# A change to a kernel

A Trainium2 kernel in Tile. Each change is traced through the code before it is run; then its result is given, and at the end why.

## The inputs

The reference program's inputs, by name, type and shape:

~~~text
x: float32 [64, 128, 256]
ctx_1024: float32 [64, 128, 256]
mask_BxSxS2_ik1: int32 [64, 128, 128]
L0_attn_W_attn: float32 [256, 768]
L0_attn_b_attn: float32 [768]
L0_attn_W_proj: float32 [256, 256]
L0_attn_b_proj: float32 [256]
L0_attn_bias_table: float32 [32, 16]
L0_xattn_Wq: float32 [256, 256]
L0_xattn_Wk: float32 [256, 256]
L0_xattn_Wv: float32 [256, 256]
L0_xattn_Wo: float32 [256, 256]
L0_ffn_w_gate: float32 [704, 256]
L0_ffn_w_up: float32 [704, 256]
L0_ffn_w_down: float32 [256, 704]
~~~

## The kernel

This version passes the check below. Lines that stand in the diff are not repeated here, as marked.

~~~python
import math
from contextlib import ExitStack
import concourse.bass as bass
import concourse.tile as tile
from concourse import mybir
# ... lines 6 to 12 stand in the diff
AX = mybir.AxisListType
# ... lines 14 to 160 stand in the diff
        for b in range(GB):
# ... lines 162 to 358 stand in the diff
                    kn = min(P, FF - kt * P)
# ... lines 360 to 409 stand in the diff
    hot = np.zeros((NBUCKET + 1, 255), np.float32)
    for j in range(255):
        d = j - 127
        if d < 0:
            hot[NBUCKET, j] = 1.0
            continue
        b = d
        if d >= max_exact:
            b = max_exact + int(math.log(d / max_exact) / math.log(128 / max_exact) * (NBUCKET - max_exact))
        hot[min(b, NBUCKET - 1), j] = 1.0
    both = np.zeros((NBUCKET + 1, 2, 256), np.float32)
# ... lines 421 to 462 stand in the diff
        "w_up": i["L0_ffn_w_up"],
        "w_down": i["L0_ffn_w_down"],
    }
def kernel(**inputs):
    import numpy as _np
    import concourse.bacc as _bacc
    from concourse.bass_utils import run_bass_kernel_spmd as _run
    nc = _bacc.Bacc("TRN2", target_bir_lowering=False, num_devices=1)
    arrays, args = {}, []
    for name, a in _layout({k: _np.asarray(v) for k, v in inputs.items()}).items():
        a = _np.ascontiguousarray(a)
        arrays[f"in_{name}_dram"] = a
        args.append(nc.dram_tensor(f"in_{name}_dram", a.shape, mybir.dt.from_np(a.dtype), kind="ExternalInput").ap())
    args.append(nc.dram_tensor("out_0_dram", (NB, T, C), F32, kind="ExternalOutput").ap())
    with tile.TileContext(nc) as tc:
        kernel_body(tc, *args)
    r = _run(nc, [arrays], core_ids=[0])
    return r.results[0]["out_0_dram"]
~~~

## The check

Each version is built for the chip and then run in the instruction-level simulator with its race detector on. The run must end, and the outputs must be finite and agree with the reference within bounds. A version can fail by a data race, a semaphore race, a deadlock, NaN or inf, wrong values, a read of memory that it has not written, or a refusal by the build. The simulator fills memory that was never written with NaN and refuses most reads of bytes that still belong to an earlier tile. Tile gives a tile its slot at its first write; tiles of one tag take their slots in the order in which the code first writes them, while other ready work may be reordered; a deadlock over slots is found when the kernel is built. The race detector takes semaphore waits and drains, with what follows from them, as order. Queue order serves between TensorE's matmuls and transposes, except in the row-tile case below; on another engine it does not order a compute instruction's write after an earlier compute instruction's read, whatever the distance. It also counts as data races, when nothing orders them, two engines on one PSUM bank and 32-partition quadrant, reads included; two matmuls from different row tiles of one tiling mode into one bank and quadrant; and two Pool instructions in which different Q7 cores both read or both write the same 16 partitions, the cores being counted from each operand's start partition. A wait on an engine's compute instruction covers its earlier compute instructions. Most reads of SBUF or PSUM bytes last written under another tensor's name are refused, padding included.

## Change 1, to the kernel above

~~~diff
--- before.py
+++ after.py
@@ -6,7 +6,9 @@
 from concourse.masks import make_identity
 from concourse._compat import with_exitstack
 F32 = mybir.dt.float32
+F32R = mybir.dt.float32r
 BF16 = mybir.dt.bfloat16
+F16 = mybir.dt.float16
 I32 = mybir.dt.int32
 AF = mybir.ActivationFunctionType
 ALU = mybir.AluOpType
@@ -14,147 +16,109 @@
 P = 128
 NB, T, C = 64, 128, 256
 H, DK = 16, 16
-NHG, NHR = 4, 4
 NBUCKET = 32
 FF = 704
 QB = 16
 GB = 2
 GT = GB * T
+NG = NB // GB
+HB = 4
 NEG = -(2.0**100)
 EPS = 1e-5
 BELOW_ONE = 1.0 - 2.0**-24
 ROUND_C = 1.5 * 2.0**22
 EXP_BITS = 0x7F800000
+LIFT = 12.0 * math.log(2.0)
 WB = 88
 NKD = 6
+NROW = 6 * DK
+NST = 4
 @with_exitstack
 def kernel_body(
     ctx: ExitStack,
     tc: tile.TileContext,
     x, cx, mask, wq1, wk1, wv1, bq1, bk1, bv1, wp1, bp1, table, onehot, flip,
-    wq2, wk2, kone, wv2, wo2, w_gate, w_up, w_down, out,
+    wq2, wk2, wv2, wo2, w_gate, w_up, w_down, out,
 ):
     nc = tc.nc
     PSUM = bass.MemoryType.PSUM
+    DRAM = bass.MemoryType.DRAM
     const = ctx.enter_context(tc.tile_pool(name="const", bufs=1))
-    ps_mm = ctx.enter_context(tc.tile_pool(name="ps_mm", bufs=4, space=PSUM))
+    ps_mm = ctx.enter_context(tc.tile_pool(name="ps_mm", bufs=3, space=PSUM))
     ps_sc = ctx.enter_context(tc.tile_pool(name="ps_sc", bufs=4, space=PSUM))
+    ps_y = ctx.enter_context(tc.tile_pool(name="ps_y", bufs=1, space=PSUM))
+    io = ctx.enter_context(tc.tile_pool(name="io", bufs=2))
+    act = ctx.enter_context(tc.tile_pool(name="act", bufs=2))
+    att = ctx.enter_context(tc.tile_pool(name="att", bufs=2))
+    ff = ctx.enter_context(tc.tile_pool(name="ff", bufs=1))
+    small = ctx.enter_context(tc.tile_pool(name="small", bufs=4))
+    dram = ctx.enter_context(tc.tile_pool(name="dram", bufs=4, space=DRAM))
     def mm_tile(name):
         return ps_mm.tile([P, 512], F32, tag="mm", name=name)
     ident = const.tile([P, P], F32, name="ident")
     make_identity(nc, ident)
     ident_b = const.tile([P, P], BF16, name="ident_b")
     nc.vector.tensor_copy(ident_b, ident)
-    eps_t = const.tile([P, 1], F32, name="eps_t")
-    nc.vector.memset(eps_t, EPS)
-    def load_w(src, name):
-        t = const.tile([P, src.shape[0] // P, src.shape[1]], F32, name=name)
-        nc.sync.dma_start(t, src.rearrange("(c p) n -> p c n", p=P))
-        return t
-    def load_rows(src, name):
-        t = const.tile([P, src.shape[1]], F32, name=name)
+    ident_r = const.tile([P, P], F32R, name="ident_r")
+    nc.vector.tensor_copy(ident_r, ident)
+    mhalf = const.tile([P, GB], F32, name="mhalf")
+    nc.vector.memset(mhalf, -0.5)
+    def split(dst_h, dst_l, src):
+        nc.scalar.copy(dst_h, src)
+        nc.vector.tensor_tensor(dst_l, src, dst_h.bitcast(F32), ALU.subtract)
+    def load_w(src, name, scale=None):
+        st = ff.tile([P, 2, C], F32, tag="hf", bufs=2, name=f"{name}_st")
+        nc.sync.dma_start(st, src.rearrange("(c p) n -> p c n", p=P))
+        if scale is not None:
+            nc.vector.tensor_scalar(st, st, scale, None, ALU.mult)
+        w = const.tile([P, 2, 2, C], F32R, name=name)
+        split(w[:, 0], w[:, 1], st)
+        return w
+    def load_rows(pool, src, name, **kw):
+        t = pool.tile([P, src.shape[1]], F32, name=name, **kw)
         nc.sync.dma_start(t, src.to_broadcast([P, src.shape[1]]))
         return t
     def load_flat(src, name):
         t = const.tile(list(src.shape), F32, name=name)
         nc.sync.dma_start(t, src)
         return t
-    wk2_sb, wv2_sb = load_w(wk2, "wk2_sb"), load_w(wv2, "wv2_sb")
-    wq1_sb, wk1_sb, wv1_sb = load_w(wq1, "wq1_sb"), load_w(wk1, "wk1_sb"), load_w(wv1, "wv1_sb")
-    wp1_sb = load_w(wp1, "wp1_sb")
-    wq2_sb, wo2_sb = load_w(wq2, "wq2_sb"), load_w(wo2, "wo2_sb")
-    bq1_sb, bk1_sb, kone_sb = load_flat(bq1, "bq1_sb"), load_flat(bk1, "bk1_sb"), load_flat(kone, "kone_sb")
-    bv1_sb, bp1_sb = load_rows(bv1, "bv1_sb"), load_rows(bp1, "bp1_sb")
-    NPAD = 3
-    pads = []
-    for i in range(NPAD):
-        t = const.tile([P, NHG, P], F32, name=f"pad{i}")
-        nc.gpsimd.memset(t, 0.0)
-        pads.append(t)
-    def fp4(pool, dst, src, rows, n, tag, nm):
+    bq1_sb, bk1_sb = load_flat(bq1, "bq1_sb"), load_flat(bk1, "bk1_sb")
+    nc.vector.tensor_scalar(bq1_sb, bq1_sb, 1.0 / math.sqrt(DK), None, ALU.mult)
+    bias_q = const.tile([P, H, T], BF16, name="bias_q")
+    bias_k = const.tile([P, 2, H, T], F32R, name="bias_k")
+    wgu = const.tile([P, 2, 2, 2, FF], F32R, name="wgu")
+    wd = const.tile([P, 2, NKD, C], F32R, name="wd")
+    bvp = const.tile([P, C], F32, name="bvp")
+    qst, kst = [], []
+    for i in range(NST):
+        qst.append(const.tile([P, H, T], BF16, name=f"qst{i}"))
+        kst.append(const.tile([P, H, T], BF16, name=f"kst{i}"))
+        nc.gpsimd.memset(kst[i][NROW : NROW + 2], 1.0)
+    def fp4(dst, src, rows, n, nm, half=False, exact=False):
         nb = n // QB
-        amax = pool.tile([P, nb], F32, tag=f"{tag}_amax", name=f"amax_{nm}")[:rows]
-        rec = pool.tile([P, nb], F32, tag=f"{tag}_rec", name=f"rec_{nm}")[:rows]
-        xn = pool.tile([P, n], F32, tag=f"{tag}_xn", name=f"xn_{nm}")[:rows]
-        st = pool.tile([P, n], F32, tag=f"{tag}_st", name=f"st_{nm}")[:rows]
+        amax = small.tile([P, FF // QB], F32, tag="amax", bufs=2, name=f"amax_{nm}")[:rows, :nb]
+        rec = small.tile([P, FF // QB], F32, tag="rec", bufs=2, name=f"rec_{nm}")[:rows, :nb]
+        xn = ff.tile([P, FF], F32, tag="xn", name=f"xn_{nm}")[:rows, :n]
+        st = ff.tile([P, FF], F32, tag="st", name=f"st_{nm}")[:rows, :n]
+        f = 0.5 if half else 1.0
         def blk(ap):
             return ap.rearrange("p (b k) -> p b k", k=QB)
         def bcast(ap):
             return ap.unsqueeze(2).to_broadcast([rows, nb, QB])
         nc.vector.tensor_reduce(amax, blk(src), AX.X, ALU.max, apply_absolute_value=True)
-        nc.vector.tensor_scalar(amax, amax, 1.0 / 6.0, 1e-12, ALU.mult, ALU.max)
+        nc.vector.tensor_scalar(amax, amax, f / 6.0, 1e-12, ALU.mult, ALU.max)
         nc.vector.reciprocal(rec, amax)
-        nc.vector.tensor_tensor(blk(xn), blk(src), bcast(rec), ALU.mult)
-        nc.vector.tensor_scalar(xn, xn, BELOW_ONE, None, ALU.mult)
-        nc.vector.tensor_scalar(xn.bitcast(I32), xn.bitcast(I32), 1, None, ALU.bitwise_or)
+        if exact:
+            nc.vector.tensor_tensor(blk(xn), blk(src), bcast(rec), ALU.mult)
+            nc.vector.tensor_scalar(xn, xn, BELOW_ONE, None, ALU.mult)
+            nc.vector.tensor_scalar(xn.bitcast(I32), xn.bitcast(I32), 1, None, ALU.bitwise_or)
+        else:
+            nc.vector.scalar_tensor_tensor(blk(xn), blk(src), f * BELOW_ONE, bcast(rec), ALU.mult, ALU.mult)
         nc.vector.tensor_scalar(st.bitcast(I32), xn.bitcast(I32), EXP_BITS, None, ALU.bitwise_and)
         nc.vector.tensor_scalar(st, st, 1.0, ROUND_C, ALU.max, ALU.mult)
         nc.vector.tensor_tensor(xn, xn, st, ALU.add)
         nc.gpsimd.tensor_tensor(xn, xn, st, ALU.subtract)
         nc.gpsimd.tensor_tensor(blk(dst), blk(xn), bcast(amax), ALU.mult)
-    wgu = const.tile([P, 2, 2, FF], F32, name="wgu")
-    wd = const.tile([P, NKD, C], F32, name="wd")
-    bias_q = const.tile([P, NHR, NHG, T], F32, name="bias_q")
-    bias_k = const.tile([P, NHR, NHG, T], F32, name="bias_k")
-    with tc.tile_pool(name="bprep", bufs=1) as bp, tc.tile_pool(
-        name="bdram", bufs=1, space=bass.MemoryType.DRAM
-    ) as bd:
-        tab_sb = bp.tile([NBUCKET + 1, H], F32, name="tab_sb")
-        nc.scalar.dma_start(tab_sb, table)
-        oh_sb = bp.tile([NBUCKET + 1, 2, 256], F32, name="oh_sb")
-        nc.scalar.dma_start(oh_sb, onehot)
-        flip_sb = bp.tile([P, P], F32, name="flip_sb")
-        nc.scalar.dma_start(flip_sb, flip)
-        line = mm_tile("line")
-        nc.tensor.matmul(line[:H, :], tab_sb, oh_sb.rearrange("b o j -> b (o j)"), start=True, stop=True)
-        line_sb = bp.tile([H, 2, 256], F32, name="line_sb")
-        nc.vector.tensor_copy(line_sb.rearrange("h o j -> h (o j)"), line[:H, :])
-        line_d = bd.tile([H, 2, 256], F32, name="line_d")
-        nc.sync.dma_start(line_d, line_sb)
-        for o, dst in ((0, bias_q), (1, bias_k)):
-            rev = bp.tile([P, NHR, NHG, T], F32, name=f"rev{o}")
-            for r in range(NHR):
-                src = bass.AP(
-                    tensor=line_d.tensor,
-                    offset=line_d.offset + r * 512 + o * 256,
-                    ap=[[1, P], [NHR * 512, NHG], [1, T]],
-                )
-                nc.sync.dma_start(rev[:, r], src)
-            for r in range(NHR):
-                fp = mm_tile(f"fl{o}{r}")
-                nc.tensor.matmul(fp, flip_sb, rev[:, r].rearrange("p g t -> p (g t)"), start=True, stop=True)
-                nc.scalar.copy(dst[:, r].rearrange("p g t -> p (g t)"), fp)
-    with tc.tile_pool(name="wprep", bufs=1) as wpool:
-        for m, src in ((0, w_gate), (1, w_up)):
-            wn = wpool.tile([P, 8, C], F32, tag="wn", name=f"wn{m}")
-            wf = wn.rearrange("p a k -> p (a k)")
-            nc.scalar.dma_start(wn[:WB], src.rearrange("(a p) k -> p a k", p=WB))
-            fp4(wpool, wf[:WB], wf[:WB], WB, 8 * C, "w", f"w{m}")
-            for a in range(8):
-                tp = mm_tile(f"wt{m}{a}")
-                for k in range(2):
-                    nc.tensor.transpose(tp[:, k * P : k * P + WB], wn[:WB, a, k * P : (k + 1) * P], ident[:WB, :WB])
-                nc.scalar.copy(
-                    wgu[:, :, m, a * WB : (a + 1) * WB],
-                    tp[:, : 2 * P].rearrange("p (k n) -> p k n", k=2)[:, :, :WB],
-                )
-        wn = wpool.tile([P, 2, FF], F32, tag="wn", name="wnd")
-        wf = wn.rearrange("p a k -> p (a k)")
-        nc.scalar.dma_start(wn, w_down.rearrange("(a p) k -> p a k", p=P))
-        fp4(wpool, wf, wf, P, 2 * FF, "w", "wd")
-        for kt in range(NKD):
-            kn = min(P, FF - kt * P)
-            tp = mm_tile(f"wdt{kt}")
-            for a in range(2):
-                nc.tensor.transpose(tp[:kn, a * P : (a + 1) * P], wn[:, a, kt * P : kt * P + kn], ident)
-            nc.scalar.copy(wd[:kn, kt, :], tp[:kn, :C])
-    io = ctx.enter_context(tc.tile_pool(name="io", bufs=2))
-    act = ctx.enter_context(tc.tile_pool(name="act", bufs=2))
-    qk = ctx.enter_context(tc.tile_pool(name="qk", bufs=3))
-    att = ctx.enter_context(tc.tile_pool(name="att", bufs=2))
-    ff = ctx.enter_context(tc.tile_pool(name="ff", bufs=2))
-    small = ctx.enter_context(tc.tile_pool(name="small", bufs=4))
-    n_pad = [0]
     def layernorm(src, nm):
         st = small.tile([P, GB, 6], F32, tag="bn", name=f"bn_{nm}")
         mv = small.tile([P, GB, 2], F32, tag="mv", name=f"mv_{nm}")
@@ -162,197 +126,288 @@
             nc.vector.bn_stats(st[:, b], src[:, b])
             nc.vector.bn_aggr(mv[:, b], st[:, b])
         rs = small.tile([P, GB], F32, tag="rs", name=f"rs_{nm}")
-        nc.scalar.activation(rs, mv[:, :, 1], AF.Sqrt, bias=eps_t)
-        nc.vector.reciprocal(rs, rs)
-        xn = act.tile([P, GB, C], F32, tag="xn", name=f"ln_{nm}")
-        for b in range(GB):
-            nc.vector.tensor_scalar(
-                xn[:, b], src[:, b], mv[:, b, 0:1], rs[:, b : b + 1], ALU.subtract, ALU.mult
+        nc.vector.tensor_scalar(rs, mv[:, :, 1], EPS, None, ALU.add)
+        nc.gpsimd.tensor_tensor(rs, rs, mhalf, ALU.pow)
+        ln = act.tile([P, GB, C], F32, tag="ln", name=f"ln_{nm}")
+        for b in range(GB):
+            nc.vector.tensor_scalar(ln[:, b], src[:, b], mv[:, b, 0:1], rs[:, b : b + 1], ALU.subtract, ALU.mult)
+        return ln
+    def transposed(src, nm):
+        tp = mm_tile(f"tp_{nm}").rearrange("p (c t) -> p c t", c=2)
+        for b in range(GB):
+            for c in range(2):
+                nc.tensor.transpose(tp[:, c, b * T : (b + 1) * T], src[:, b, c * P : (c + 1) * P], ident)
+        dst = act.tile([P, 2, 2, GT], F32R, tag="xT", name=f"xT_{nm}")
+        split(dst[:, 0], dst[:, 1], tp)
+        return dst
+    def dense(dst, lhs, rhs, nk=2):
+        n = 0
+        for i in range(nk):
+            for a, b in ((0, 0), (0, 1), (1, 0)):
+                nc.tensor.matmul(dst, lhs(a, i), rhs(b, i), start=(n == 0), stop=(n == 3 * nk - 1))
+                n += 1
+    def heads_t(srcT, w, nm, bias=None):
+        pp = mm_tile(f"pp_{nm}").rearrange("p (b t k) -> p b t k", b=GB, t=2)
+        for t in range(2):
+            dense(
+                pp[:, :, t],
+                lambda a, i: w[:, a, i, t * P : (t + 1) * P],
+                lambda a, i: srcT[:, a, i].rearrange("p (b k) -> p b k", b=GB),
             )
-        return xn
-    def transposed(src, tag, nm):
-        dst = act.tile([P, 2, GT], F32, tag=tag, name=f"tr_{nm}")
-        for c in range(2):
-            tp = mm_tile(f"tp_{nm}_{c}")
-            for b in range(GB):
-                nc.tensor.transpose(tp[:, b * T : (b + 1) * T], src[:, b, c * P : (c + 1) * P], ident)
-            nc.scalar.copy(dst[:, c], tp[:, :GT])
+        parts = act.tile([P, GB, 3, 2, T], BF16, tag="parts", name=f"parts_{nm}")
+        rest = act.tile([P, GB, 2, T], F32, tag="rest", bufs=1, name=f"rest_{nm}")
+        hi, mi, lo = (parts[:, :, a].rearrange("p b t k -> p b (t k)") for a in range(3))
+        rest_f = rest.rearrange("p b t k -> p b (t k)")
+        if bias is None:
+            pf = pp.rearrange("p b t k -> p b (t k)")
+            nc.scalar.copy(hi, pf)
+            nc.vector.tensor_tensor(rest_f, pf, hi, ALU.subtract)
+        else:
+            for t in range(2):
+                nc.scalar.activation(parts[:, :, 0, t], pp[:, :, t], AF.Identity, bias=bias[:, t : t + 1])
+                nc.vector.scalar_tensor_tensor(
+                    rest[:, :, t], pp[:, :, t], bias[:, t : t + 1], parts[:, :, 0, t], ALU.add, ALU.subtract
+                )
+        nc.scalar.copy(mi, rest_f)
+        nc.gpsimd.tensor_tensor(lo, rest_f, mi, ALU.subtract)
+        dd = dram.tile([GB, 3, C, T], BF16, tag="dd", name=f"dd_{nm}", bufs=8)
+        for b in range(GB):
+            nc.sync.dma_start(
+                dd[b].rearrange("a (t p) k -> p (a t) k", p=P), parts[:, b].rearrange("p a t k -> p (a t) k")
+            )
+        return dd
+    def values(srcT, w, nm):
+        dst = act.tile([P, GB, H, 3 * DK + 1], BF16, tag="v", bufs=3, name=f"v_{nm}")
+        nc.gpsimd.memset(dst[:, :, :, 3 * DK :], 1.0)
+        for b in range(GB):
+            vp = mm_tile(f"vp_{nm}_{b}")[:, :C]
+            dense(vp, lambda a, i: srcT[:, a, i, b * T : (b + 1) * T], lambda a, i: w[:, a, i])
+            v3 = vp.rearrange("p (h d) -> p h d", d=DK)
+            lo, hi, mi = (dst[:, b, :, i * DK : (i + 1) * DK] for i in range(3))
+            rest = act.tile([P, H, DK], F32, tag="vrest", bufs=1, name=f"vrest_{nm}_{b}")
+            nc.scalar.copy(hi, v3)
+            nc.vector.tensor_tensor(rest, v3, hi, ALU.subtract)
+            nc.scalar.copy(mi, rest)
+            nc.gpsimd.tensor_tensor(lo, rest, mi, ALU.subtract)
         return dst
-    def heads_t(srcT, w, tag, nm, bias=None, scale=None):
-        dst = qk.tile([P, NHG, GT], F32, tag=tag, name=f"{tag}_{nm}")
-        for g in range(NHG):
-            pp = mm_tile(f"pp_{tag}_{nm}_{g}")[:, :GT]
-            for c in range(2):
-                nc.tensor.matmul(pp, w[:, c, g * P : (g + 1) * P], srcT[:, c], start=(c == 0), stop=(c == 1))
-            if bias is None:
-                nc.scalar.mul(dst[:, g], pp, scale)
-            elif scale is None:
-                nc.scalar.activation(dst[:, g], pp, AF.Identity, bias=bias[:, g : g + 1])
-            else:
-                nc.vector.tensor_scalar(dst[:, g], pp, bias[:, g : g + 1], scale, ALU.add, ALU.mult)
-        return dst
-    def values(srcT, w, nm, bias=None):
-        dst = qk.tile([P, GB, H, DK + 1], F32, tag="v", name=f"v_{nm}")
-        nc.gpsimd.memset(dst[:, :, :, DK : DK + 1], 1.0)
-        for b in range(GB):
-            vp = mm_tile(f"vp_{nm}_{b}")
-            for c in range(2):
-                nc.tensor.matmul(vp[:, :C], srcT[:, c, b * T : (b + 1) * T], w[:, c], start=(c == 0), stop=(c == 1))
-            v3 = vp[:, :C].rearrange("p (h d) -> p h d", d=DK)
-            if bias is None:
-                nc.scalar.copy(dst[:, b, :, :DK], v3)
-            else:
-                nc.vector.tensor_tensor(
-                    dst[:, b, :, :DK], v3, bias.rearrange("p (h d) -> p h d", d=DK), ALU.add
+    n_unit = [0]
+    class Attention:
+        def __init__(self, b, dq, dk, v, w, resid, nm, nmask=None):
+            self.b, self.v, self.nm, self.nmask, self.w, self.resid = b, v, nm, nmask, w, resid
+            self.q, self.k = qst[n_unit[0] % NST], kst[n_unit[0] % NST]
+            n_unit[0] += 1
+            qd = dq[b].rearrange("a (d h) k -> (a d) (h k)", h=H)
+            kd = dk[b].rearrange("a (d h) k -> (a d) (h k)", h=H)
+            row = 0
+            for n in (3, 2, 1):
+                nc.sync.dma_start(self.q[row : row + n * DK].rearrange("r h k -> r (h k)"), qd[: n * DK])
+                row += n * DK
+            row = 0
+            for a in (0, 0, 0, 1, 1, 2):
+                nc.sync.dma_start(
+                    self.k[row : row + DK].rearrange("r h k -> r (h k)"), kd[a * DK : (a + 1) * DK]
                 )
-        return dst
-    def scores(lhs, rhs, b, nm, nmask=None, transposed_out=False, rhs_local=False):
-        cols = slice(b * T, (b + 1) * T)
-        banks = [ps_sc.tile([P, NHG, T], F32, tag="sc", name=f"sc_{nm}_{r}") for r in range(NHR)]
-        for g in range(NHG):
-            for r in range(NHR):
-                rows = slice(32 * r, 32 * r + 32)
-                nc.tensor.matmul(
-                    banks[r][:, g],
-                    lhs[rows, g, cols],
-                    rhs[rows, g, :] if rhs_local else rhs[rows, g, cols],
-                    start=(nmask is None or g == 0),
-                    stop=(nmask is None),
-                    skip_group_check=nmask is not None,
-                )
-        if nmask is not None:
-            for r in range(NHR):
-                m, i4 = nmask[:, b], ident_b
-                l, rr = (m, i4) if transposed_out else (i4, m)
-                nc.tensor.matmul(
-                    banks[r],
-                    l,
-                    rr.unsqueeze(1).to_broadcast([P, NHG, T]),
-                    start=False,
-                    stop=True,
-                    skip_group_check=True,
-                )
-        return banks
-    class Attention:
-        def __init__(self, b, qT, kT, v, w, resid, dst, nm, nmask=None):
-            self.b, self.qT, self.kT, self.v, self.nm, self.nmask = b, qT, kT, v, nm, nmask
-            self.w, self.resid, self.dst = w, resid, dst
+                row += DK
         def maxima(self):
-            self.pad = pads[n_pad[0] % NPAD]
-            n_pad[0] += 1
-            banks = scores(self.qT, self.kT, self.b, f"{self.nm}a", self.nmask)
-            for r in range(NHR):
-                src = banks[r]
+            nm = self.nm
+            neg = small.tile([P, H], F32, tag="neg", bufs=2, name=f"neg_{nm}")
+            for g in range(H // HB):
+                bank = ps_sc.tile([P, HB, T], F32, tag="sc", name=f"sa_{nm}_{g}")
+                if self.nmask is not None:
+                    nc.tensor.matmul(
+                        bank,
+                        ident_b,
+                        self.nmask[:, self.b].unsqueeze(1).to_broadcast([P, HB, T]),
+                        start=True, stop=False, skip_group_check=True,
+                    )
+                for r in range(HB):
+                    h = g * HB + r
+                    nc.tensor.matmul(
+                        bank[:, r],
+                        self.q[:NROW, h],
+                        self.k[:NROW, h],
+                        start=(self.nmask is None),
+                        stop=True, skip_group_check=True,
+                    )
                 if self.nmask is None:
-                    src = att.tile([P, NHG, T], F32, tag="sb", name=f"sb_{self.nm}_{r}")
-                    nc.vector.tensor_tensor(src, banks[r], bias_q[:, r], ALU.add)
-                nc.vector.tensor_reduce(self.pad[:, :, 32 * r : 32 * r + 1], src, AX.X, ALU.max, negate=True)
+                    for r in range(HB):
+                        h = g * HB + r
+                        junk = att.tile([P, T], BF16, tag="junk", name=f"junk_{nm}_{h}")
+                        nc.vector.tensor_tensor_reduce(
+                            junk, bank[:, r], bias_q[:, h], op0=ALU.add, op1=ALU.max,
+                            scale=1.0, scalar=NEG, accum_out=neg[:, h : h + 1],
+                        )
+                else:
+                    nc.vector.tensor_reduce(neg[:, g * HB : (g + 1) * HB], bank, AX.X, ALU.max)
+            two = small.tile([P, 2, H], BF16, tag="two", bufs=2, name=f"two_{nm}")
+            nc.vector.tensor_scalar(neg, neg, -1.0, LIFT, ALU.mult, ALU.add)
+            nc.vector.tensor_copy(two[:, 0], neg)
+            nc.vector.tensor_tensor(two[:, 1], neg, two[:, 0], ALU.subtract)
+            tp = mm_tile(f"tm_{nm}").bitcast(BF16)[: 2 * H, :P]
+            nc.tensor.transpose(tp, two.rearrange("p a h -> p (a h)"), ident_b)
+            twoT = small.tile([2 * H, P], BF16, tag="twoT", bufs=2, name=f"twoT_{nm}")
+            nc.scalar.copy(twoT, tp)
+            dm = dram.tile([2 * H, T], BF16, tag="dm", name=f"dm_{nm}")
+            nc.sync.dma_start(dm, twoT)
+            nc.sync.dma_start(
+                self.q[NROW : NROW + 2].rearrange("r h k -> r (h k)"),
+                dm.rearrange("(a h) k -> a (h k)", a=2),
+            )
         def exps(self):
-            pt = mm_tile(f"pt_{self.nm}")
-            for g in range(NHG):
-                nc.tensor.transpose(pt[:, g * T : (g + 1) * T], self.pad[:, g], ident)
-            qa = att.tile([P, NHG, T], F32, tag="qa", name=f"qa_{self.nm}")
-            nc.vector.tensor_tensor(
-                qa,
-                pt.rearrange("p (g t) -> p g t", g=NHG),
-                self.qT[:, :, self.b * T : (self.b + 1) * T],
-                ALU.add,
-            )
-            banks = scores(self.kT, qa, self.b, f"{self.nm}b", self.nmask, transposed_out=True, rhs_local=True)
-            self.pr = att.tile([P, NHR, NHG, T], F32, tag="pr", name=f"pr_{self.nm}")
-            for r in range(NHR):
-                src = banks[r]
+            nm = self.nm
+            self.y = ps_y.tile([P, H, DK + 1], F32, tag="y", name=f"yp_{nm}")
+            for g in range(H // HB):
+                bank = ps_sc.tile([P, HB, T], F32, tag="sc", name=f"sb_{nm}_{g}")
+                hs = slice(g * HB, (g + 1) * HB)
                 if self.nmask is None:
-                    src = self.pr[:, r]
-                    nc.vector.tensor_tensor(src, banks[r], bias_k[:, r], ALU.add)
-                nc.scalar.activation(self.pr[:, r], src, AF.Exp)
+                    for a in range(2):
+                        nc.tensor.matmul(
+                            bank, ident_r, bias_k[:, a, hs], start=(a == 0), stop=False, skip_group_check=True
+                        )
+                else:
+                    nc.tensor.matmul(
+                        bank,
+                        self.nmask[:, self.b],
+                        ident_b.unsqueeze(1).to_broadcast([P, HB, T]),
+                        start=True, stop=False, skip_group_check=True,
+                    )
+                for r in range(HB):
+                    h = g * HB + r
+                    nc.tensor.matmul(
+                        bank[:, r], self.k[: NROW + 2, h], self.q[: NROW + 2, h],
+                        start=False, stop=True, skip_group_check=True,
+                    )
+                pr = att.tile([P, HB, T], F32, tag="pr", name=f"pr_{nm}_{g}")
+                nc.scalar.activation(pr, bank, AF.Exp)
+                ph = att.tile([P, HB, T], F16, tag="ph", bufs=3, name=f"ph_{nm}_{g}")
+                pl = att.tile([P, HB, T], F16, tag="pl", bufs=3, name=f"pl_{nm}_{g}")
+                nc.scalar.copy(ph, pr)
+                nc.gpsimd.tensor_tensor(pl, pr, ph, ALU.subtract)
+                for r in range(HB):
+                    h = g * HB + r
+                    vv = self.v[:, self.b, h]
+                    lo, hi, mi, mi1 = (vv[:, i * DK : (i + 1) * DK] for i in (0, 1, 2, 2))
+                    y = self.y[:, h]
+                    one = vv[:, 3 * DK :]
+                    seq = [
+                        (y[:, :DK], ph, lo), (y[:, :DK], ph, hi), (y, ph, vv[:, 2 * DK :]),
+                        (y[:, :DK], pl, hi), (y, pl, vv[:, 2 * DK :]),
+                    ]
+                    for n, (o, l, m) in enumerate(seq):
+                        nc.tensor.matmul(
+                            o, l[:, r], m, start=(h == 0 and n == 0), stop=(n == 4), skip_group_check=True
+                        )
         def output(self):
-            yp = mm_tile(f"yp_{self.nm}")
-            y3 = yp[:, : H * (DK + 1)].rearrange("p (h d) -> p h d", d=DK + 1)
-            for g in range(NHG):
-                for r in range(NHR):
-                    h = 4 * g + r
-                    nc.tensor.matmul(y3[:, h], self.pr[:, r, g], self.v[:, self.b, h], start=True, stop=True)
-            rden = small.tile([P, H], F32, tag="rden", name=f"rden_{self.nm}")
-            nc.vector.reciprocal(rden, y3[:, :, DK])
-            y = att.tile([P, C], F32, tag="y", name=f"y_{self.nm}")
+            nm = self.nm
+            rden = small.tile([P, H], F32, tag="rden", bufs=2, name=f"rden_{nm}")
+            nc.vector.reciprocal(rden, self.y[:, :, DK])
+            y = att.tile([P, C], F32, tag="y", bufs=1, name=f"y_{nm}")
             nc.vector.tensor_tensor(
                 y.rearrange("p (h d) -> p h d", d=DK),
-                y3[:, :, :DK],
+                self.y[:, :, :DK],
                 rden.unsqueeze(2).to_broadcast([P, H, DK]),
                 ALU.mult,
             )
-            tp = mm_tile(f"yt_{self.nm}")
+            tp = mm_tile(f"yt_{nm}")[:, :C]
             for c in range(2):
                 nc.tensor.transpose(tp[:, c * P : (c + 1) * P], y[:, c * P : (c + 1) * P], ident)
-            yT = att.tile([P, 2, T], F32, tag="yT", name=f"yT_{self.nm}")
-            nc.scalar.copy(yT.rearrange("p c t -> p (c t)"), tp[:, :C])
-            po = mm_tile(f"po_{self.nm}")
-            for c in range(2):
-                nc.tensor.matmul(po[:, :C], yT[:, c], self.w[:, c], start=(c == 0), stop=(c == 1))
-            nc.vector.tensor_tensor(self.dst, po[:, :C], self.resid, ALU.add)
-    NG = NB // GB
-    x1s, x2s = {}, {}
+            yT = att.tile([P, 2, 2, T], F32R, tag="yT", bufs=1, name=f"yT_{nm}")
+            split(yT[:, 0], yT[:, 1], tp.rearrange("p (c t) -> p c t", c=2))
+            po = mm_tile(f"po_{nm}")[:, :C]
+            dense(po, lambda a, i: yT[:, a, i], lambda a, i: self.w[:, a, i])
+            nc.vector.tensor_tensor(self.resid, po, self.resid, ALU.add)
+    tab_sb = small.tile([NBUCKET + 1, H], F32, name="tab_sb", bufs=1)
+    nc.scalar.dma_start(tab_sb, table)
+    oh_sb = ff.tile([NBUCKET + 1, 2, 256], F32, tag="hf", bufs=2, name="oh_sb")
+    nc.scalar.dma_start(oh_sb, onehot)
+    flip_sb = att.tile([P, P], F32, tag="y", bufs=1, name="flip_sb")
+    nc.scalar.dma_start(flip_sb, flip)
+    line = mm_tile("line")
+    nc.tensor.matmul(line[:H, :], tab_sb, oh_sb.rearrange("b o j -> b (o j)"), start=True, stop=True)
+    line_sb = ff.tile([H, 2, 256], F32, tag="hf", bufs=2, name="line_sb")
+    nc.vector.tensor_copy(line_sb.rearrange("h o j -> h (o j)"), line[:H, :])
+    line_d = dram.tile([H, 2, 256], F32, name="line_d", bufs=1)
+    nc.scalar.dma_start(line_d, line_sb)
+    for o in range(2):
+        for g in range(H // HB):
+            rev = ff.tile([P, HB, T], F32, tag="hf", bufs=2, name=f"rev{o}{g}")
+            src = bass.AP(
+                tensor=line_d.tensor,
+                offset=line_d.offset + g * HB * 512 + o * 256,
+                ap=[[1, P], [512, HB], [1, T]],
+            )
+            nc.scalar.dma_start(rev, src)
+            fp = mm_tile(f"fl{o}{g}")
+            nc.tensor.matmul(fp, flip_sb, rev.rearrange("p g t -> p (g t)"), start=True, stop=True)
+            fp = fp.rearrange("p (g t) -> p g t", g=HB)
+            hs = slice(g * HB, (g + 1) * HB)
+            if o == 0:
+                nc.scalar.copy(bias_q[:, hs], fp)
+            else:
+                split(bias_k[:, 0, hs], bias_k[:, 1, hs], fp)
+    xgs, ctxs = {}, {}
+    def load(gi):
+        bs = slice(gi * GB, (gi + 1) * GB)
+        xg = xgs[gi] = io.tile([P, GB, C], F32, tag="xg", bufs=5, name=f"xg{gi}")
+        nc.sync.dma_start(xg, x[bs].rearrange("b t d -> t b d"))
     def self_units(gi):
+        xg = xgs[gi]
+        lnT = transposed(layernorm(xg, f"a{gi}"), f"a{gi}")
+        dq = heads_t(lnT, wq1_sb, f"aq{gi}", bq1_sb)
+        dk = heads_t(lnT, wk1_sb, f"ak{gi}", bk1_sb)
+        v = values(lnT, wv1_sb, f"a{gi}")
+        nc.gpsimd.tensor_tensor(xg, xg, bvp.unsqueeze(1).to_broadcast([P, GB, C]), ALU.add)
+        return [Attention(b, dq, dk, v, wp1_sb, xg[:, b], f"a{gi}_{b}") for b in range(GB)]
+    def cross_keys(gi):
         bs = slice(gi * GB, (gi + 1) * GB)
-        xg = io.tile([P, GB, C], F32, tag="xg", name=f"xg{gi}")
-        nc.sync.dma_start(xg, x[bs].rearrange("b t d -> t b d"))
-        lnT = transposed(layernorm(xg, f"a{gi}"), "lnT", f"a{gi}")
-        qT = heads_t(lnT, wq1_sb, "qT", f"a{gi}", bq1_sb, 1.0 / math.sqrt(DK))
-        kT = heads_t(lnT, wk1_sb, "kT", f"a{gi}", bk1_sb)
-        v = values(lnT, wv1_sb, f"a{gi}", bv1_sb)
-        xb = act.tile([P, GB, C], F32, tag="xb", bufs=3, name=f"xb{gi}")
-        nc.gpsimd.tensor_tensor(xb, xg, bp1_sb.unsqueeze(1).to_broadcast([P, GB, C]), ALU.add)
-        x1 = x1s[gi] = act.tile([P, GB, C], F32, tag="x1", bufs=3, name=f"x1_{gi}")
-        return [Attention(b, qT, kT, v, wp1_sb, xb[:, b], x1[:, b], f"a{gi}_{b}") for b in range(GB)]
-    def cross_units(gi):
-        bs = slice(gi * GB, (gi + 1) * GB)
-        cg = io.tile([P, GB, C], F32, tag="cg", name=f"cg{gi}")
+        cg = io.tile([P, GB, C], F32, tag="cg", bufs=1, name=f"cg{gi}")
         nc.sync.dma_start(cg, cx[bs].rearrange("b t d -> t b d"))
-        mg = io.tile([P, GB, T], I32, tag="mg", name=f"mg{gi}")
+        mg = io.tile([P, GB, T], I32, tag="mg", bufs=1, name=f"mg{gi}")
         nc.sync.dma_start(mg, mask[bs].rearrange("b t s -> t b s"))
         nm = act.tile([P, GB, T], BF16, tag="nm", name=f"nm{gi}")
         nc.vector.tensor_scalar(nm, mg, 0.0, NEG, ALU.is_equal, ALU.mult)
-        cT = transposed(cg, "cT", f"c{gi}")
-        kT = heads_t(cT, wk2_sb, "kT", f"c{gi}", kone_sb)
+        cT = transposed(cg, f"c{gi}")
+        dk = heads_t(cT, wk2_sb, f"ck{gi}")
         v = values(cT, wv2_sb, f"c{gi}")
-        x1 = x1s.pop(gi)
-        lnT = transposed(layernorm(x1, f"c{gi}"), "lnT", f"d{gi}")
-        qT = heads_t(lnT, wq2_sb, "qT", f"c{gi}", scale=1.0 / math.sqrt(DK))
-        x2 = x2s[gi] = act.tile([P, GB, C], F32, tag="x2", bufs=3, name=f"x2_{gi}")
-        return [Attention(b, qT, kT, v, wo2_sb, x1[:, b], x2[:, b], f"c{gi}_{b}", nm) for b in range(GB)]
+        ctxs[gi] = (nm, dk, v)
+    def cross_units(gi):
+        xg = xgs[gi]
+        nm, dk, v = ctxs.pop(gi)
+        lnT = transposed(layernorm(xg, f"c{gi}"), f"d{gi}")
+        dq = heads_t(lnT, wq2_sb, f"cq{gi}")
+        return [Attention(b, dq, dk, v, wo2_sb, xg[:, b], f"c{gi}_{b}", nm) for b in range(GB)]
     def ffn(gi):
         bs = slice(gi * GB, (gi + 1) * GB)
-        x2 = x2s.pop(gi)
-        ln = layernorm(x2, f"f{gi}")
+        xg = xgs.pop(gi)
+        ln = layernorm(xg, f"f{gi}")
         lnf = ln.rearrange("p b d -> p (b d)")
-        fp4(ff, lnf, lnf, P, GB * C, "q", f"x{gi}")
+        fp4(lnf, lnf, P, GB * C, f"x{gi}")
+        xT = transposed(ln, f"f{gi}")
         yield
-        xT = transposed(ln, "fT", f"f{gi}")
         hfs = []
         for b in range(GB):
-            cols = slice(b * T, (b + 1) * T)
-            hf = ff.tile([P, FF], F32, tag="hf", name=f"hf{gi}_{b}", bufs=3)
+            hf = ff.tile([P, FF], F32, tag="hf", bufs=2, name=f"hf{gi}_{b}")
             for half in range(2):
                 nn = slice(half * (FF // 2), (half + 1) * (FF // 2))
-                gp = mm_tile(f"gp{gi}_{b}_{half}")
-                up = mm_tile(f"up{gi}_{b}_{half}")
+                gp = mm_tile(f"gp{gi}_{b}_{half}")[:, : FF // 2]
+                up = mm_tile(f"up{gi}_{b}_{half}")[:, : FF // 2]
                 for m, dst in ((0, gp), (1, up)):
-                    for c in range(2):
-                        nc.tensor.matmul(
-                            dst[:, : FF // 2], xT[:, c, cols], wgu[:, c, m, nn], start=(c == 0), stop=(c == 1)
-                        )
-                nc.scalar.activation(hf[:, nn], gp[:, : FF // 2], AF.Silu)
-                nc.vector.tensor_tensor(hf[:, nn], up[:, : FF // 2], hf[:, nn], ALU.mult)
+                    dense(
+                        dst,
+                        lambda a, i: xT[:, a, i, b * T : (b + 1) * T],
+                        lambda a, i: wgu[:, a, i, m, nn],
+                    )
+                th = ff.tile([P, FF // 2], F32, tag="th", name=f"th{gi}_{b}_{half}")
+                nc.scalar.activation(th, gp, AF.Tanh, scale=0.5)
+                nc.vector.scalar_tensor_tensor(hf[:, nn], th, 1.0, gp, ALU.add, ALU.mult)
+                nc.vector.tensor_tensor(hf[:, nn], up, hf[:, nn], ALU.mult)
+            fp4(hf, hf, P, FF, f"h{gi}_{b}", half=True)
             hfs.append(hf)
-        yield
-        for b in range(GB):
-            fp4(ff, hfs[b], hfs[b], P, FF, "q", f"h{gi}_{b}")
-        yield
-        og = io.tile([P, GB, C], F32, tag="og", name=f"og{gi}")
+            yield
         for b in range(GB):
             hf = hfs[b]
-            hT = ff.tile([P, NKD, T], F32, tag="hT", name=f"hT{gi}_{b}")
+            hT = ff.tile([P, 2, NKD - 1, T], F32R, tag="hT", name=f"hT{gi}_{b}")
+            hE = ff.tile([P, T], F32R, tag="hE", name=f"hE{gi}_{b}")
             for k0, k1 in ((0, 4), (4, NKD)):
                 tp = mm_tile(f"ht{gi}_{b}_{k0}")
                 for kt in range(k0, k1):
@@ -360,50 +415,117 @@
                     nc.tensor.transpose(
                         tp[:kn, (kt - k0) * T : (kt - k0 + 1) * T], hf[:, kt * P : kt * P + kn], ident
                     )
-                if k0 == 0:
-                    nc.scalar.copy(hT[:, 0:4].rearrange("p k t -> p (k t)"), tp)
-                else:
-                    nc.scalar.copy(hT[:, 4], tp[:, :T])
-                    nc.scalar.copy(hT[:64, 5], tp[:64, T : 2 * T])
-            po = mm_tile(f"dp{gi}_{b}")
+                kf = min(k1, NKD - 1)
+                tf = tp[:, : (kf - k0) * T].rearrange("p (k t) -> p k t", t=T)
+                split(hT[:, 0, k0:kf], hT[:, 1, k0:kf], tf)
+                if k1 == NKD:
+                    te = tp[:64, T : 2 * T]
+                    nc.scalar.copy(hE[:64], te)
+                    nc.vector.tensor_tensor(hE[64:], te, hE[:64].bitcast(F32), ALU.subtract)
+            po = mm_tile(f"dp{gi}_{b}")[:, :C]
+            dense_n = [(hT[:, a, i], wd[:, w, i]) for i in range(NKD - 1) for a, w in ((0, 0), (0, 1), (1, 0))]
+            dense_n += [(hE, wd[:, 0, NKD - 1]), (hE, wd[:, 1, NKD - 1])]
+            for n, (l, r) in enumerate(dense_n):
+                nc.tensor.matmul(po, l, r, start=(n == 0), stop=(n == len(dense_n) - 1))
+            nc.vector.tensor_tensor(xg[:, b], po, xg[:, b], ALU.add)
+            if b == GB - 1:
+                nc.scalar.dma_start(out[bs].rearrange("b t d -> t b d"), xg)
+        yield
+    def prep_ffn():
+        for m, src in ((0, w_gate), (1, w_up)):
+            for a0 in range(0, 8, 2):
+                wn = ff.tile([P, FF], F32, tag="hf", bufs=2, name=f"wn{m}{a0}")[:WB, : 2 * C]
+                w3 = wn.rearrange("p (a k) -> p a k", a=2)
+                nc.scalar.dma_start(
+                    w3, src[a0 * WB : (a0 + 2) * WB].rearrange("(a p) k -> p a k", p=WB)
+                )
+                fp4(wn, wn, WB, 2 * C, f"w{m}{a0}", exact=True)
+                tp = mm_tile(f"wt{m}{a0}").rearrange("p (k a n) -> p k a n", k=2, a=2)
+                for a in range(2):
+                    for k in range(2):
+                        nc.tensor.transpose(tp[:, k, a, :WB], w3[:, a, k * P : (k + 1) * P], ident[:WB, :WB])
+                for a in range(2):
+                    nn = slice((a0 + a) * WB, (a0 + a + 1) * WB)
+                    split(wgu[:, 0, :, m, nn], wgu[:, 1, :, m, nn], tp[:, :, a, :WB])
+        nc.vector.memset(wd[64:, 1, NKD - 1].bitcast(F32), 0.0)
+        for a in range(2):
+            wn = ff.tile([P, FF], F32, tag="hf", bufs=2, name=f"wnd{a}")
+            nc.scalar.dma_start(wn, w_down[a * P : (a + 1) * P])
+            fp4(wn, wn, P, FF, f"wd{a}", exact=True)
+            nn = slice(a * P, (a + 1) * P)
             for kt in range(NKD):
                 kn = min(P, FF - kt * P)
-                nc.tensor.matmul(po[:, :C], hT[:kn, kt], wd[:kn, kt], start=(kt == 0), stop=(kt == NKD - 1))
-            nc.vector.tensor_tensor(og[:, b], po[:, :C], x2[:, b], ALU.add)
-        nc.scalar.dma_start(out[bs].rearrange("b t d -> t b d"), og)
-        yield
-    def turns():
-        for m in range(NG + 1):
-            mine = self_units(m) if m < NG else [None] * GB
-            theirs = [None] * GB
-            for b in range(GB):
-                yield mine[b]
-                if b == 0 and m >= 1:
-                    theirs = cross_units(m - 1)
-                yield theirs[b]
-        for _ in range(3):
-            yield None
-    def steps():
-        for gi in range(NG):
-            for _ in ffn(gi):
-                yield gi
-    FIRST_FFN = 4 * GB + 2
-    assert GB == 2
-    line_up = [None] * 3
-    feed, ffn_steps = turns(), steps()
-    for n in range(2 * GB * (NG + 1) + 3):
-        if line_up[-2]:
-            line_up[-2].exps()
-        if line_up[-3]:
-            line_up[-3].output()
-        if n >= FIRST_FFN:
-            next(ffn_steps)
-        unit = next(feed)
-        if unit:
-            unit.maxima()
-        line_up.append(unit)
-    for _ in ffn_steps:
-        pass
+                tp = mm_tile(f"wdt{a}{kt}")[:kn, :P]
+                nc.tensor.transpose(tp, wn[:, kt * P : kt * P + kn], ident)
+                split(wd[:kn, 0, kt, nn], wd[:kn, 1, kt, nn], tp)
+                if kn < P:
+                    nc.scalar.copy(wd[64:, 0, kt, nn], tp)
+    load(0)
+    wq1_sb = load_w(wq1, "wq1_sb", 1.0 / math.sqrt(DK))
+    wk1_sb, wv1_sb = load_w(wk1, "wk1_sb"), load_w(wv1, "wv1_sb")
+    def bias_out():
+        bv = small.tile([P, 2], F32, bufs=1, name="bv_sb")
+        nc.scalar.dma_start(bv, bv1)
+        wf = ff.tile([P, 2, C], F32, tag="hf", bufs=2, name="wp_f")
+        nc.sync.dma_start(wf, wp1.rearrange("(c p) n -> p c n", p=P))
+        bp = load_rows(att, bp1, "bp_sb", tag="y", bufs=1)
+        tp = mm_tile("bvp_ps")[:, :C]
+        for c in range(2):
+            nc.tensor.matmul(
+                tp, bv[:, c : c + 1].to_broadcast([P, P]), wf[:, c], start=(c == 0), stop=(c == 1)
+            )
+        nc.vector.tensor_tensor(bvp, tp, bp, ALU.add)
+    bias_out()
+    sched = {}
+    def at(n, f):
+        sched.setdefault(n, []).append(f)
+    units = {}
+    LAST = 4 * NG + 16
+    for gi in range(NG):
+        n0 = 4 * gi
+        for b in range(GB):
+            units[n0 + b] = ("a", gi, b)
+            units[n0 + 6 + b] = ("c", gi, b)
+    made = {}
+    def make(kind, gi):
+        made[kind, gi] = self_units(gi) if kind == "a" else cross_units(gi)
+    wp1_sb = load_w(wp1, "wp1_sb")
+    make("a", 0)
+    wk2_sb, wv2_sb = load_w(wk2, "wk2_sb"), load_w(wv2, "wv2_sb")
+    wq2_sb, wo2_sb = load_w(wq2, "wq2_sb", 1.0 / math.sqrt(DK)), load_w(wo2, "wo2_sb")
+    live = {}
+    ffns = {}
+    for n in range(LAST):
+        for k in (2,):
+            if n - k in live:
+                live.pop(n - k).output()
+        if n - 1 in live:
+            live[n - 1].exps()
+        fg = (n - 10) // 4
+        if n >= 10 and 0 <= fg < NG:
+            if fg not in ffns:
+                ffns[fg] = ffn(fg)
+            next(ffns[fg], None)
+        if n in units:
+            kind, gi, b = units[n]
+            live[n] = made[kind, gi][b]
+            live[n].maxima()
+        gi, r = n // 4, n % 4
+        if r == 0 and gi + 1 < NG:
+            load(gi + 1)
+        if r == 1 and gi + 1 < NG:
+            make("a", gi + 1)
+        if r == 2 and gi < NG:
+            cross_keys(gi)
+        if r == 3 and gi < NG:
+            pass
+        if n == 2:
+            prep_ffn()
+        if r == 0 and 1 <= gi <= NG:
+            make("c", gi - 1)
+    for f in ffns.values():
+        for _ in f:
+            pass
 def _buckets():
     import numpy as np
     max_exact = NBUCKET // 2
@@ -421,42 +543,30 @@
     both[:, 0, :255] = hot[:, ::-1]
     both[:, 1, :255] = hot
     return both
-def _padded_heads(w):
-    import numpy as np
-    o = np.zeros(w.shape[:-1] + (NHG, NHR, 32), w.dtype)
-    o[..., 1 : 1 + DK] = w.reshape(w.shape[:-1] + (NHG, NHR, DK))
-    return o
+def _by_dim(w):
+    return w.reshape(w.shape[:-1] + (H, DK)).swapaxes(-1, -2).reshape(w.shape)
 def _layout(i):
     import numpy as np
     wa, ba = i["L0_attn_W_attn"], i["L0_attn_b_attn"]
-    def cols(w):
-        return _padded_heads(w).reshape(w.shape[0], NHG * P)
-    def rows(b, one=False):
-        o = _padded_heads(b)
-        if one:
-            o[..., 0] = 1.0
-        return np.ascontiguousarray(o.reshape(NHG, P).T)
     table = np.full((NBUCKET + 1, H), NEG, np.float32)
     table[:NBUCKET] = i["L0_attn_bias_table"]
-    zero = np.zeros((C,), np.float32)
     return {
         "x": i["x"],
         "cx": i["ctx_1024"],
         "mask": i["mask_BxSxS2_ik1"],
-        "wq1": cols(wa[:, :C]),
-        "wk1": cols(wa[:, C : 2 * C]),
+        "wq1": _by_dim(wa[:, :C]),
+        "wk1": _by_dim(wa[:, C : 2 * C]),
         "wv1": wa[:, 2 * C :],
-        "bq1": rows(ba[:C]),
-        "bk1": rows(ba[C : 2 * C], one=True),
-        "bv1": ba[2 * C :].reshape(1, C),
+        "bq1": _by_dim(ba[:C]).reshape(2, P).T,
+        "bk1": _by_dim(ba[C : 2 * C]).reshape(2, P).T,
+        "bv1": ba[2 * C :].reshape(2, P).T,
         "wp1": i["L0_attn_W_proj"],
         "bp1": i["L0_attn_b_proj"].reshape(1, C),
         "table": table,
         "onehot": _buckets(),
         "flip": np.eye(P, dtype=np.float32)[::-1],
-        "wq2": cols(i["L0_xattn_Wq"].T),
-        "wk2": cols(i["L0_xattn_Wk"].T),
-        "kone": rows(zero, one=True),
+        "wq2": _by_dim(i["L0_xattn_Wq"].T),
+        "wk2": _by_dim(i["L0_xattn_Wk"].T),
         "wv2": i["L0_xattn_Wv"].T,
         "wo2": i["L0_xattn_Wo"].T,
         "w_gate": i["L0_ffn_w_gate"],
~~~

### Trace

1. Hunks in order.
 - Constants: `NG`, `HB`, `LIFT`, `NROW = 96`, `NST = 4`; types F32R and F16.
 - Pools: ps_mm 3, ps_sc 4, ps_y 1, and a DRAM pool.
 - Weights become hi/lo F32R pairs (`split`). There are persistent tiles `qst[0..3]`, `kst[0..3]`, `bias_q`, `bias_k`, `wgu`, `wd`, `bvp`.
 - `fp4` gets `half` and `exact`. Layernorm uses a Pool `pow`.
 - `transposed`, `dense`, `heads_t` and `values` are rewritten around splits, with DRAM tag `dd` (8).
 - `Attention` loads q and k into `qst`/`kst` in `__init__`. `maxima`, `exps` and `output` are rewritten.
 - Bias setup, `load`, `self_units`, `cross_keys`, `cross_units`, `ffn` and `prep_ffn` are new or changed.
 - The driver is a loop over `n` with `make`. The host layout becomes dimension-major.

2. Do the PSUM pools fit? 3 + 4 + 1 = 8 banks. Every mm tile is 512 fp32, and `ps_y` holds 16 × 17 × 4 = 1088 bytes. They fit.

3. Does SBUF fit? Per partition:
 - const: eight weights 32768, `wgu` 22528, `wd` 12288, bias tiles 20480, q/k tiles 32768, identities 1280, `bvp` 1024, about 123136 in all.
 - io 13312, act about 31936, att about 13824, ff 18304, small about 2 KB.
 
 The total is near 202500 bytes against about 208 KiB. About 10 KiB remain.

4. Does the projection layout match its reader? `_by_dim` puts column d*16+h. `pp[:, :, t]` holds columns t*128..t*128+127, and the store writes channel `(t p)`. The reader uses `"a (d h) k -> (a d) (h k)"`, and the strides merge because C*T = 16*H*T. q rows are hi,mi,lo,hi,mi,hi; k rows are hi,hi,hi,mi,mi,lo. The six products pair correctly. The second `dense` start in the same bank clears bits only, after the first half is complete.

5. Are rows 96 and 97 written before `exps` reads 98 rows? For k, `nc.gpsimd.memset(kst[i][NROW : NROW + 2], 1.0)` writes them once and nothing overwrites them. For q, the end of `maxima` writes them by DMA from `dm`. Both exist under the same tile name.

6. Is the y accumulation sound? Only h=0, n=0 has start, which clears the bank's bits. For each head the first write to columns 0..15 overwrites, and column 16 is first met by the third matmul, bit clear, so it overwrites too. The seed is correct, and `stop` has no hardware effect. Score banks with a mask or bias start once over 512 columns and then accumulate, which is right as well.

7. Is the tail of the down projection complete? `hE[:64]` is the high part and `hE[64:]` the low part, both from te's 64 rows. `wd[64:, 0, 5]` repeats the high weights and `wd[64:, 1, 5]` is zeroed, while `split` writes the first 64 rows. All 128 rows are written. The two SBUF/PSUM inputs of the subtraction both start at partition 0.

8. Do tile slots deadlock? For `v` (3 slots): a0, a1 at n=1, c0 at n=2. a2 at n=5 takes a0's slot, last read at n=2. c1 at n=6 takes a1's slot, last read by `exps` of unit 5, which is written earlier in n=6. For `xg` (5 slots): group g ends its FFN at n=4g+13 and group g+5 loads at 4g+16. For `hf` (2 slots): both are live in one FFN, and the next FFN starts after. `ps_y`: `output` of n-2 precedes `exps` of n-1. No cycle appears.

9. The persistent `qst`/`kst` tiles have no pool rotation, so the choice of index matters. Constructions, each taking two indices by `n_unit[0] % NST`:
 - before the loop, `make("a", 0)`: units at n=0,1, indices 0,1.
 - end of n=1, `make("a", 1)`: units at n=4,5, indices 2,3.
 - end of n=4, `make("c", 0)`: units at n=6,7, indices 0,1.
 - end of n=5, `make("a", 2)`: units at n=8,9, indices 2,3.
 - end of n=8, `make("c", 1)`: indices 0,1.
 - end of n=9, `make("a", 3)`: indices 2,3.

10. Is each index free when it is reloaded? Each unit runs `maxima` at its n and `exps` at n+1.
 - c0 reload of 0,1 at n=4: the previous units ended their `exps` at n=1 and 2. Free.
 - a2 reload of 2,3 at the end of n=5: unit 4 (index 2) ran `exps` earlier in n=5, so it is free. Unit 5, which is a1_1 at index 3, has only run `maxima` in n=5. Its call `if n - 1 in live: live[n - 1].exps()` comes at n=6.
 
 So the DMAs in a2_1's `__init__` overwrite `qst[3]` and `kst[3]` rows 0..95 before a1_1's `exps`, in program order.

11. Does anything save a1_1? Tile orders the write after the `maxima` reads and the `exps` read after the write, because it follows program order on the tile. That is race-free but gives the later data. Rows 96 and 97 still hold a1_1's negated maxima, as a2_1's `maxima` has not run. `exps` thus forms exp(scores of a2_1 − maxima of a1_1 + LIFT), multiplied by a1_1's values. Normalisation cancels the shift but not the foreign attention pattern.

12. How often? Middle trip n=9: a2_1 is overwritten by a3_1. Last, at n=121: gi=30 and `make("a", 31)` overwrites a30_1. a31_1 at n=125 has no successor. a0_1 at index 1 escapes. So batch element 1 of groups 1 to 30 is wrong. Cross units: unit 7's `exps` at n=8 precedes `make("c", 1)` at the end of n=8, so those are intact.

13. Could this become inf first? Foreign scores may exceed the old maximum. `ph` is F16, with a maximum near 65504 against the lifted 4096, so a gap above ln 16 ≈ 2.77 makes inf and then NaN through `pl`. That depends on the size of the inputs, which is not printed. Moderate scores stay finite.

14. Weighing: space, banks, layout, accumulation and slots close. The certain fault is the reuse of index 3 between `maxima` and `exps`, giving another batch's probabilities in 30 batch elements on every schedule. Nothing unordered or unwritten is involved, as Tile orders the accesses. The forecast is finite wrong values, with overflow to NaN as the lesser possibility.

Verdict before the run: it gives wrong values (chance of passing: 4 in 100).

### Result

The version produced NaN or inf.

~~~text
NonfiniteError: ph_a1_1_0_1704 has 3 nonfinite elements, 0.00457763671875%
~~~

## Trying a fix

Step 10 found it: `ph_a1_1_0` is a1_1's first F16 tile, and 3 of its 65536 elements overflow as step 13 feared. Index 3 must be reloaded only after a1_1's `exps`; loading in `maxima` supplies that, whereas delaying `make` would disturb `xT` slots.

~~~diff
--- before.py
+++ after.py
@@ -197,6 +197,8 @@
             self.q, self.k = qst[n_unit[0] % NST], kst[n_unit[0] % NST]
             n_unit[0] += 1
-            qd = dq[b].rearrange("a (d h) k -> (a d) (h k)", h=H)
-            kd = dk[b].rearrange("a (d h) k -> (a d) (h k)", h=H)
+            self.dq, self.dk = dq, dk
+        def maxima(self):
+            qd = self.dq[self.b].rearrange("a (d h) k -> (a d) (h k)", h=H)
+            kd = self.dk[self.b].rearrange("a (d h) k -> (a d) (h k)", h=H)
             row = 0
             for n in (3, 2, 1):
@@ -209,5 +211,4 @@
                 )
                 row += DK
-        def maxima(self):
             nm = self.nm
             neg = small.tile([P, H], F32, tag="neg", bufs=2, name=f"neg_{nm}")
~~~

Unit 9 now reloads index 3 at n=9, after unit 5's `exps` at n=6; every other index also gets its next load after its last `exps`. No SBUF is added. The `dd` tiles live longer. Rows 96 and 97 keep their writers. A numeric fault hidden behind the overflow is the main remaining risk. Chance of passing: 86 in 100.

The patched version passed the check.

The run confirms that loading in `maxima` cures the fault; the patched version was not run on a chip. Every unit's load now stands later in the code: a2_1's at n=9 instead of the end of n=5. That "delaying `make` would disturb `xT` slots" was not run: beside `ffn`'s tile the second slot still frees, so no deadlock follows.

## Why change 1 failed

A tile allocated once carries no owner: Tile keeps program order on its bytes, so a load written before the previous unit's last read replaces that unit's data. Before the change `qT` and `kT` were new tiles of pool `qk`, whose slots are reused only after their last use. By the code a chip would be harmed too: 30 batch elements would get foreign attention even where nothing overflowed (not run).

The trace in hindsight. Steps 9 to 12 reached the cause and named a1_1 as the first unit hit. Step 14 ranked its symptom wrongly. Step 13 computed the right threshold, "a gap above ln 16 ≈ 2.77 makes inf", and step 14 let "Moderate scores stay finite" settle it, without counting the chances.

The count was in the printed code. One overwritten unit compares 16 × 128 = 2048 row maxima with unrelated rows, and 30 units give 61440. One excess in any of them suffices. An inf in `ph` is also met on the way, before any output is compared with the reference, so the overflow outranks wrong values whenever it occurs.

The input scale is not printed, so before the run the overflow was likely rather than certain. In step 12, "a31_1 at n=125 has no successor" is right for self-attention units only: c31_1 reloads index 3 at the end of n=128, but a31_1's `exps` came at n=126, so the count of 30 stands. The patched version passed, so no second fault showed in the check.

To carry over. When persistent tiles are indexed by a construction counter, compare each reload with the last use of the same index, not with its first use. If stale maxima then feed an exponential stored in a narrow float, count how many rows could pass its headroom before forecasting finite values.
